# A change to a kernel

A Trainium2 kernel in raw Bass. Each change is traced through the code before it is run; then its result is given, and at the end why.

## The inputs

The reference program's inputs, by name, type and shape:

~~~text
x: float32 [3125, 128]
src: int32 [100000]
dst: int32 [100000]
edge_type_8: int32 [100000]
edge_weight1: float32 [100000, 1]
L0_gnn_W1l: float32 [128, 128]
L0_gnn_b1: float32 [128]
L0_gnn_W1r: float32 [128, 128]
L0_gnn_W2l: float32 [128, 128]
L0_gnn_b2: float32 [128]
L0_gnn_W2r: float32 [128, 128]
L1_gnn_q_w0: float32 [128, 128]
L1_gnn_q_b0: float32 [128]
L1_gnn_k_w0: float32 [128, 128]
L1_gnn_k_b0: float32 [128]
L1_gnn_v_w0: float32 [128, 128]
L1_gnn_v_b0: float32 [128]
L1_gnn_s_w0: float32 [128, 128]
L1_gnn_s_b0: float32 [128]
L1_gnn_q_w1: float32 [128, 128]
L1_gnn_q_b1: float32 [128]
L1_gnn_k_w1: float32 [128, 128]
L1_gnn_k_b1: float32 [128]
L1_gnn_v_w1: float32 [128, 128]
L1_gnn_v_b1: float32 [128]
L1_gnn_s_w1: float32 [128, 128]
L1_gnn_s_b1: float32 [128]
L2_gnn_Wq: float32 [128, 128]
L2_gnn_bq: float32 [128]
L2_gnn_Wk: float32 [128, 128]
L2_gnn_bk: float32 [128]
L2_gnn_Wv: float32 [128, 128]
L2_gnn_bv: float32 [128]
L2_gnn_Wo: float32 [128, 128]
L2_gnn_bo: float32 [128]
L2_gnn_edge_bias: float32 [8, 8]
L2_gnn_W1: float32 [128, 128]
L2_gnn_b1: float32 [128]
L2_gnn_W2: float32 [128, 128]
L2_gnn_b2: float32 [128]
L2_gnn_g1: float32 [128]
L2_gnn_be1: float32 [128]
L2_gnn_g2: float32 [128]
L2_gnn_be2: float32 [128]
L3_gnn_W1: float32 [128, 128]
L3_gnn_b1: float32 [128]
L3_gnn_W2: float32 [128, 128]
L3_gnn_b2: float32 [128]
~~~

## The kernel

This version passes the check below. Parts that the changes do not touch are left out, as marked.

~~~python
from contextlib import ExitStack
import concourse.bass as bass
from concourse import mybir
F32 = mybir.dt.float32
BF16 = mybir.dt.bfloat16
F8 = mybir.dt.float8e4
I32 = mybir.dt.int32
U8 = mybir.dt.uint8
ALU = mybir.AluOpType
ACT = mybir.ActivationFunctionType
AX = mybir.AxisListType
P = 128
N = 3125
E = 100000
D = 128
# ... lines 16 to 21 left out
NP = P
NODES = NP * NB
EVEN = 112
GROUP = 14
GROUPS = 56
# ... lines 27 to 38 left out
SHARE = 7
# ... lines 40 to 91 left out
BLOCKS = [(b, min(b + PER_BANK, NB)) for b in range(0, NB, PER_BANK)]
NBLK = len(BLOCKS)
PIECE = NB // PIECES
QBUF = 3
# ... lines 96 to 115 left out
def in_stages(phase, after=0):
# ... lines 117 to 121 left out
def out_last(phase, after=0):
# ... lines 123 to 127 left out
def ordered(phase, order, after=0):
# ... lines 129 to 147 left out
def gnn_kernel(nc, A):
    JOB, TAKEN, BY_VECTOR = job_plan()
    MARK = {}
# ... lines 151 to 155 left out
    with ctx:
        def sb(name, shape, dt=F32):
            return ctx.enter_context(nc.sbuf_tensor(name, shape, dt))
        def sem(name):
            return ctx.enter_context(nc.semaphore(name))
# ... lines 161 to 187 left out
        H = sb("H", [P, NB, D])
# ... lines 189 to 219 left out
        next_on = sb("next_on", [P, GROUPS], U8)
# ... lines 221 to 226 left out
        before = sb("before", [P, 1], I32)
# ... lines 228 to 285 left out
        GD, GS = GROUP * D, (GROUP + 1) * D
        far_q = {k: arena[:, WINDOW_AT:WINDOW_AT + GD].rearrange("p (j f) -> p j f", j=GROUP)
                 for k in range(PASSES) if KINDS[k] == ATT}
        dB = [work[:, b * GS:(b + 1) * GS] for b in range(2)]
        OS = work[:, 2 * GS:3 * GS]
        ODD_AT = 3 * GS
# ... lines 292 to 362 left out
        ua_flat = UA[:, :, :, :, :].rearrange("p b a h t -> p (b a h t)")
        cell_slice = ua_flat[:, 0:COPIES].bitcast(I32)
        cell_window = ua_flat[:, 32:32 + COPIES]
        cell_after = ua_flat[:, 64:64 + COPIES]
        cell_after_i = ua_flat[:, 96:96 + COPIES].bitcast(I32)
        firsts_i = ua_flat[0:FIRST_P, 128:128 + FIRSTS].bitcast(I32)
        first_at = ua_flat[0:FIRST_P, 144:144 + FIRSTS]
        slice_no = ua_flat[0:FIRST_P, 160:160 + FIRSTS]
        slice_no_i = ua_flat[0:FIRST_P, 176:176 + FIRSTS].bitcast(I32)
        node_no_i = ua_flat[:, 192:192 + NB].bitcast(I32)
        node_cell = ua_flat[:, 224:224 + NB]
        node_part = ua_flat[:, 256:256 + NB]
        node_part_i = ua_flat[:, 288:288 + NB].bitcast(I32)
        node_half = ua_flat[:, 320:320 + NB]
        sum_i = rden[:, :, :].rearrange("p i h -> p (i h)")[:, 0:NB].bitcast(I32)
        hot_at = head[:, 0:ROW_PICKS].bitcast(I32)
        hot_base = head[:, ROW_PICKS:2 * ROW_PICKS].bitcast(I32)
        hot_edge = tails[:, 2, 0:ROW_PICKS].bitcast(I32)
        ident_bf = carE[:, 0, 0:P // 2].bitcast(BF16)
        ones_sq = carE[:, 1, 0:P // 2].bitcast(BF16)
        def count_set(k, b):
            return count_sets[b % 2 if k == 0 else b % 3].bitcast(BF16).rearrange("p (t c) -> p t c", t=NB)
        def by_edge(a):
            return a.rearrange("p (f t) -> p t f", t=GROUP + 1)[:, 1:GROUP + 1, :]
        def column(a, t):
            return a.rearrange("p (f t) -> p f t", t=GROUP + 1)[:, :, t]
        banks_ps = ctx.enter_context(nc.psum_tensor("banks_ps", [P, 4 * 512], F32))
        bank = [banks_ps[:, b * 512:(b + 1) * 512] for b in range(4)]
        pair_ps = ctx.enter_context(nc.psum_tensor("pair_ps", [P, 4 * 512], F32))
        hist_ps, flag_ps = pair_ps[:, 0:512], pair_ps[:, 512:1024]
        iota_ps = flag_ps[:, 384:384 + LO]
        ebias_ps = flag_ps[:, 448:448 + HEADS * TYPES].rearrange("p (h k) -> p h k", k=TYPES)
        cin_ps, cout_ps = pair_ps[:, 1024:1536], pair_ps[:, 1536:2048]
        msg = banks_ps[:, 0:GS]
        prod = pair_ps[:, 0:GD].rearrange("p (j f) -> p j f", j=GROUP)
        next_q = pair_ps[:, GD:GS]
        crow_ps = [*bank, cin_ps]
        cells_ps = [(flag_ps if g < TURN else cout_ps)[:, 304:304 + COPIES] for g in range(COPIES)]
        def product_ps(k, b):
            return cin_ps if k == 0 or b % 2 == 0 else hist_ps
        picked_ps = [ps[:, 0:MAKE * P].rearrange("p (u e) -> p u e", u=MAKE) for ps in (cin_ps, cout_ps)]
        upright_ps = [ps[:, 0:MAKE * D].rearrange("p (j f) -> p j f", j=MAKE) for ps in (hist_ps, flag_ps)]
        LA_AT = 512
        LA = banks_ps[:, LA_AT:LA_AT + HEADS * (GROUP + 1)].rearrange("p (h t) -> p h t", h=HEADS)
# ... lines 407 to 412 stand in the diff
        s_weights = sem("weights_loaded")
        s_parts = sem("bias_parts_laid")
        s_const = sem("constants_made")
        s_zero = sem("constants_cleared")
        s_before = sem("before_loaded")
        s_flagT = sem("flags_transposed")
        s_vec = sem("vec_done")
        s_pe = sem("pe_jobs")
        s_act = sem("act_jobs")
        s_evict = sem("projections_taken")
        s_brows = sem("bias_rows_stored")
        s_brow = sem("bias_rows_spread")
        s_root = sem("roots_taken")
        s_norm = sem("norm_scaled")
        s_table = sem("tables_stored")
        s_idx = sem("indices_staged")
        s_land = [sem(f"rows_landed{s}") for s in range(RING)]
        s_window = [sem(f"windows_landed{s}") for s in range(2)]
        s_moved = sem("windows_moved_on")
        s_query = sem("edge_queries_landed")
        s_laid = sem("queries_laid")
        s_order = sem("order_checked")
        s_spilled = sem("unsorted_stored")
        s_other = sem("other_edges_loaded")
        s_rank = sem("rank_steps")
        s_row = sem("ranked_rows_laid")
        s_placed = sem("ranked_rows_stored")
        s_back = sem("sorted_edges_loaded")
        s_far = sem("far_windows_summed")
        s_on = sem("carried_on")
        s_store = [sem(f"rows_stored{o}") for o in range(OUT)]
        s_agg = sem("agg_groups")
        s_spread = sem("rows_spread")
        s_att = sem("att_steps")
        s_weigh = sem("weights_exped")
        s_rows = sem("att_rows_laid")
        s_hot = sem("hots_made")
        s_hist = sem("hist_groups")
        s_bias = sem("bias_steps")
        s_off = sem("offsets_summed")
        s_info = sem("node_info_stored")
        s_infold = sem("node_info_loaded")
        s_kvq = [sem(f"kvq_stored{i}") for i in range(QBUF)]
        s_turned = sem("pick_columns_turned")
# ... lines 457 to 510 left out
            turn, i = (g - ROW_FROM) // 2, (g - ROW_FROM) % 2
            return att_number(k) * ROW_PICKS + turn * ROW_TURN + i * ROW_SHARE[0]
        def hots_loaded(n):
            return 16 * (n // 2 + 1)
        def units_loaded(k, i):
            return 16 * (att_number(k) * len(range(i % UNIT_BUF, UNITS, UNIT_BUF)) + i // UNIT_BUF + 1)
        def made(k):
            return list(range(picks(k, GROUPS - 1)))
        def at(k, b):
            return k * NCB + b
        def batches(b):
            return range(b * PER_CBLOCK, CBLOCKS[b][1] // BATCH)
        def hist_group(n):
            b, i = divmod(n, PER_CBLOCK)
            g = (b - HIST_FROM) * HIST_EACH + i
            return g if b >= HIST_FROM and i < HIST_EACH and g < HGROUPS else None
        HIST_TO = HIST_FROM + HGROUPS // HIST_EACH
        def slots_stored(k, b):
            return 16 * (k * len(range(b % 2, NCB, 2)) + b // 2 + 1)
        def loaded_counts(b):
            return 16 * (b // 3 + 1)
        def step_of(u):
            return GROUP - 1 - u
        def made_group(k, g):
            return (GROUPS - PICK_FROM) * sum(bool(made(j)) for j in range(k)) + g - PICK_FROM
        def source_loads(k, g):
            return 16 * ((GROUPS - PICK_FROM) // 2 * sum(bool(made(j)) for j in range(k)) + (g - PICK_FROM) // 2 + 1)
        land_count = {}
        so_far = [0] * RING
        for pass_k in range(2, PASSES):
            for group in range(GROUPS):
                so_far[group % RING] += 16 * (GROUP - picks(pass_k, group) - row_picks(pass_k, group))
                land_count[pass_k, group] = so_far[group % RING]
        def landed(k, g):
            return land_count[k, g]
        def window_landed(k, span):
            return 16 * (att_number(k) * (SPANS // 2) + span // 2 + 1)
        def window_moved(k, g):
            return att_number(k) * (MOVES * SPANS) + g // SHARE * MOVES + g % SHARE
        def stored(k, g):
            return 16 * ((k - 2) * (GROUPS // OUT + g % OUT) + g // OUT)
        def scanned(k, g):
            return sum(KINDS[j] == MAX for j in range(k)) * GROUPS + g + 1
# ... lines 554 to 560 stand in the diff
        far_base = {k: per_att(k, lambda j: 2) for k in range(PASSES)}
        def after_a(k, g, i):
            first = A_STEPS[k] * g + B_STEPS * (g - 1)
            if isinstance(g, int) and g == 0:
                first = 0
            if isinstance(g, int) and g == GROUPS - 1 and i > 1:
                first += B_STEPS
            return first + att_base[k] + i
        def after_b(k, g, i):
            if isinstance(g, int) and g == GROUPS - 2:
                return (GROUPS - 1) * A_STEPS[k] + 1 + B_STEPS * g + att_base[k] + i
            na = GROUPS if isinstance(g, int) and g == GROUPS - 1 else g + 2
            return na * A_STEPS[k] + B_STEPS * g + att_base[k] + i
        W_ORDER = ["L0_gnn_W1l", "L0_gnn_W1r", "L0_gnn_W2l", "L0_gnn_W2r",
                   "L1_gnn_k_w0", "L1_gnn_v_w0", "L1_gnn_q_w0", "L1_gnn_s_w0",
                   "L1_gnn_k_w1", "L1_gnn_v_w1", "L1_gnn_q_w1", "L1_gnn_s_w1",
                   "L2_gnn_Wk", "L2_gnn_Wv", "L2_gnn_Wq", "L2_gnn_Wo", "L2_gnn_W1", "L2_gnn_W2",
                   "L3_gnn_W1", "L3_gnn_W2"]
        B_ORDER = ["L0_gnn_b1", "L0_gnn_b2", "L2_gnn_bo", "L2_gnn_b2", "L3_gnn_b1", "L3_gnn_b2",
                   "L1_gnn_k_b0", "L1_gnn_v_b0", "L1_gnn_q_b0", "L1_gnn_s_b0",
                   "L1_gnn_k_b1", "L1_gnn_v_b1", "L1_gnn_q_b1", "L1_gnn_s_b1",
                   "L2_gnn_bk", "L2_gnn_bv", "L2_gnn_bq"]
        FIRST_BIAS = {2: "L1_gnn_k_b0", 3: "L1_gnn_k_b1", 4: "L2_gnn_bk"}
        AFFINE = ["L2_gnn_g1", "L2_gnn_be1", "L2_gnn_g2", "L2_gnn_be2"]
        wi = {n: i for i, n in enumerate(W_ORDER)}
        bi = {n: i for i, n in enumerate(B_ORDER)}
        colb = sb("colb", [P, 1])
        N_WEIGHTS = len(W_ORDER) + len(B_ORDER) + len(AFFINE) + 2
        def cin_count(k):
            return k - 1
        def table_count(k):
            return 16 * NBLK * sum(KINDS[j] == MAX for j in range(k + 1))
        def kvq_stores(b):
            return 2
        def kvq_count(k, b):
            mine = range(b % QBUF, NBLK, QBUF)
            return 16 * (att_number(k) * sum(kvq_stores(i) for i in mine) + sum(kvq_stores(i) for i in mine if i <= b))
        def node_count(k, b):
            return 16 * (BLOCKS[b][1] - BLOCKS[b][0]) * (k + 1)
        def slot_out(k, g):
            return out_att[:, g % OUT, :, :] if KINDS[k] == ATT else out_plain
        block = ctx.enter_context(nc.Block())
        @block.vector
        def _(v):
            done = [0]
            def step(ins, mark=None):
                done[0] += 1
                ins.then_inc(s_vec, 1)
                v.wait_ge(s_vec, done[0])
                if mark:
                    MARK[mark] = done[0]
# ... lines 612 to 616 left out
            def spread(a, b, last=D):
                b0, b1 = BLOCKS[b]
                return a[0:NP, b0:b1].unsqueeze(2).to_broadcast([NP, b1 - b0, last])
# ... lines 620 to 649 left out
            def rank_edges():
# ... lines 651 to 658 left out
                with v.Fori(0, P) as j:
# ... lines 660 to 665 left out
                    with v.Fori(0, STEPS // SEVERAL) as a:
                        mine = bass.ds(a * SEVERAL, SEVERAL)
                        n = at + a * 3 + 2
                        counted(v.tensor_tensor(below, bound[:, mine].unsqueeze(2).to_broadcast(wide),
                                                other.unsqueeze(1).to_broadcast(wide), ALU.is_gt), n + 1)
# ... lines 671 to 759 left out
            step(v.tensor_copy(tails[:, 1, :], small[:, 1:2].to_broadcast([P, P])))
            step(v.tensor_copy(tails[:, 0, :], small[:, 3:4].to_broadcast([P, P])), "whole")
# ... lines 762 to 771 left out
            step(v.tensor_tensor(typef, dstf, dstf[:, 0:1].to_broadcast([P, STEPS]), ALU.is_equal))
# ... lines 773 to 781 left out
            step(v.tensor_tensor(ahead, by_window, by_window[:, :, 0:1].to_broadcast([P, STEPS // SPAN, SPAN]),
# ... lines 783 to 789 left out
            step(v.tensor_scalar(next_on[:, 1:GROUPS], moved, 0.0, None, ALU.is_gt))
# ... lines 791 to 798 left out
            def flatten_cells(j):
# ... lines 800 to 802 left out
                step(v.tensor_tensor(rel_i[:, 0:n, :], raw[:, g0:g1, :],
                                     cell_window[:, g0:g1].unsqueeze(2).to_broadcast([P, n, SLICE]), ALU.subtract))
# ... lines 805 to 811 left out
            def cell_hots(n):
# ... lines 813 to 817 left out
                for hot, tab, no, width in ((lo_hot, lo_tab, lo_no, P), (key_hot, key_tab, key_no, KEYS)):
                    wide = [P, RUNS, width, RUN]
                    ins = v.tensor_tensor(hot[n % 2], tab[:, mine].rearrange("p (h c) -> p h c", c=RUN).unsqueeze(2)
                                          .to_broadcast(wide), no.unsqueeze(1).to_broadcast(wide), ALU.is_equal)
# ... lines 822 to 901 left out
            def take_block_apart(k, b):
# ... lines 903 to 909 left out
                rows3 = H[:, b0:b1, :]
                rest = work[:, REST_AT:REST_AT + (b1 - b0) * D].rearrange("p (i f) -> p i f", f=D)
                step(v.tensor_copy(parts3[:, 0, b0:b1, :], rows3))
                step(v.tensor_tensor(rest, rows3, parts3[:, 0, b0:b1, :], ALU.subtract))
# ... lines 914 to 921 left out
            def hots(g):
                mine = slice(g * HEDGES, (g + 1) * HEDGES)
                ready(s_hist, g)
                for part, hot, width in ((0, hot_lo, LO), (1, hot_hi, HI)):
                    wide = [P, HPAIRS, width, PAIR]
                    v.tensor_tensor(hot[:, g % 2, :, :, :],
                                    lohi[:, part, mine].rearrange("p (j e) -> p j e", e=PAIR).unsqueeze(2)
                                    .to_broadcast(wide),
                                    lo_no[:, 0:width, 0:PAIR].unsqueeze(1).to_broadcast(wide),
                                    ALU.is_equal).then_inc(s_hot, 1)
            def edge_bias(g, part):
# ... lines 933 to 935 left out
                if part == 0:
                    v.tensor_tensor(hot_ty[:, :, :],
                                    typef[:, first:first + GROUP].unsqueeze(2).to_broadcast([P, GROUP, TYPES]),
                                    iota_ps[:, 0:TYPES].unsqueeze(1).to_broadcast([P, GROUP, TYPES]),
                                    ALU.is_equal).then_inc(s_bias, 1)
                elif part == 1:
                    v.tensor_tensor(bias_k,
                                    hot_ty.unsqueeze(2).to_broadcast([P, GROUP, HEADS, TYPES]),
                                    ebias_ps.unsqueeze(1).to_broadcast([P, GROUP, HEADS, TYPES]),
# ... lines 945 to 947 left out
            def part_a(k, g):
                s, b, first = g % RING, g % 2, g * GROUP
                n = 0
                def chain(ins):
                    nonlocal n
                    n += 1
                    ins.then_inc(s_att, 1)
                    v.wait_ge(s_att, after_a(k, g, n))
                wide = [P, GROUP, D]
                v.wait_ge(s_laid, g + (att_number(k) * GROUPS + 1))
                chain(v.copy_predicated(prod, late[:, first:first + GROUP].unsqueeze(2).to_broadcast(wide),
                                        next_q.unsqueeze(1).to_broadcast(wide)))
                if g + 1 < GROUPS:
                    move_on(k, g + 1)
                else:
                    part_b(k, g - 1)
                split_units(k, g)
                v.wait_ge(s_land[s], landed(k, g))
                if row_picks(k, g):
                    v.wait_ge(s_row_laid, row_pick(k, g) + row_picks(k, g))
                chain(v.tensor_tensor(prod, prod, ring[:, s, :, 0:D], ALU.mult))
                scores = UA[:, b, 1, :, 1:GROUP + 1].rearrange("p h j -> p j h")
                chain(v.tensor_reduce(scores, prod.rearrange("p j (h c) -> p j h c", c=CH), AX.X, ALU.add))
                if k == 4:
                    v.wait_ge(s_bias_in[g % BIAS_BUF], 16 * (g // BIAS_BUF + 1))
                    chain(v.tensor_tensor(scores, scores, bias_in[:, g % BIAS_BUF, :, :], ALU.add))
                chain(v.tensor_tensor_scan(flat(MS[:, s, :, :]), flat(fences[:, b, :, :]), flat(UA[:, b, 1, :, :]), 0.0,
                                           ALU.add, ALU.max))
                chain(v.tensor_tensor(UA[:, b, 0, :, 1:GROUP + 1], MS[:, s, :, 0:GROUP],
                                      fences[:, b, :, 1:GROUP + 1], ALU.add))
                chain(v.tensor_tensor(DE[:, b, :, :, :], UA[:, b, :, :, 1:GROUP + 1],
                                      MS[:, s, :, 1:GROUP + 1].unsqueeze(1).to_broadcast([P, 2, HEADS, GROUP]),
                                      ALU.subtract))
                assert n == A_STEPS[k]
            def split_units(k, g):
                if g >= len(UNITS_AT):
                    return
                if k == 2 and g == 0:
                    v.wait_ge(s_bias_kept, 16)
                for i in range(sum(UNITS_AT[:g]), sum(UNITS_AT[:g + 1])):
                    t0, t1 = i * UNIT, min((i + 1) * UNIT, NB)
                    rest = units[:, i % UNIT_BUF, 0:t1 - t0, :]
                    v.wait_ge(s_unit[i % UNIT_BUF], units_loaded(k, i))
                    for a in range(3):
                        part = row_parts(k, a, t0, t1)
                        ins = v.tensor_copy(part, rest)
                        if a < 2:
                            step(ins)
                            step(v.tensor_tensor(rest, rest, part, ALU.subtract))
                    ins.then_inc(s_split, 1)
            def move_on(k, g):
                if g % SHARE == 0:
                    return
# ... lines 1001 to 1007 stand in the diff
            def part_b(k, g):
                s, b = g % RING, g % 2
                n = 0
                def chain(ins):
                    nonlocal n
                    n += 1
                    ins.then_inc(s_att, 1)
                    v.wait_ge(s_att, after_b(k, g, n))
                v.wait_ge(s_weigh, g * 3 + (weigh_base[k] + 3))
                v.wait_ge(s_on, g + (att_number(k) * GROUPS + 1))
                chain(v.tensor_tensor_scan(flat(LS[:, s, :, :]), flat(LD[:, b, :, :]), flat(LA), 0.0,
                                           ALU.mult, ALU.add))
                vals = ring[:, s, :, D:2 * D].rearrange("p j (h c) -> p j h c", c=CH)
                wts = LA[:, :, 1:GROUP + 1].rearrange("p h j -> p j h").unsqueeze(3).to_broadcast(
# ... lines 1022 to 1028 stand in the diff
                        v.wait_ge(s_rows, rows_base[k] + 2 * g)
                    chain(v.tensor_tensor_scan(OS[:, cols], dB[b][:, cols], msg_half, 0.0, ALU.mult, ALU.add))
                assert n == B_STEPS
            def carry_scan(k):
                v.wait_ge(s_cin, cin_count(k))
                turned = cin_ps[:, 0:3 * P].rearrange("p (a q) -> p a q", a=3)
                if KINDS[k] == MAX:
                    step(v.tensor_tensor_scan(carT[:, 0, :], fenceT[:, :], turned[:, 0, :], NEG, ALU.add, ALU.max))
                else:
                    m = carT[:, 1, :]
                    step(v.tensor_tensor_scan(m, fenceT[:, :], turned[:, 1, :], 0.0, ALU.add, ALU.max))
                    step(v.tensor_copy(carE[:, 0, 0:1], fenceT[:, 0:1]))
                    step(v.tensor_tensor(carE[:, 0, 1:P], m[:, 0:P - 1], fenceT[:, 1:P], ALU.add))
                    step(v.tensor_tensor(carE[:, 0, :], carE[:, 0, :], m, ALU.subtract))
                    step(v.tensor_tensor(carE[:, 1, :], turned[:, 1, :], m, ALU.subtract), f"carry_in{k}")
                    v.wait_ge(s_cexp, att_number(k) + 1)
                    for i in (0, 2):
                        step(v.tensor_tensor(carT[:, i, :], turned[:, i, :], carE[:, 1, :], ALU.mult))
                        step(v.tensor_tensor_scan(carT[:, i, :], carE[:, 0, :], carT[:, i, :], 0.0,
                                                  ALU.mult, ALU.add))
                for i in (0, 1, 2) if KINDS[k] == ATT else (0,):
                    by_max = KINDS[k] == MAX or i == 1
                    step(v.memset(tails[:, i, 0:1], NEG if by_max else 0.0))
                    step(v.tensor_tensor(tails[:, i, 1:P], carT[:, i, 0:P - 1], (contF if by_max else contT)[:, 1:P],
                                         ALU.add if by_max else ALU.mult), f"carry{k}")
            def join_heads(k):
                v.wait_ge(s_cout, k - 1)
                if KINDS[k] != ATT:
                    v.wait_ge(s_head, 16 * (k - 1))
                    step(v.tensor_tensor(head[:, 0:D], head[:, 0:D], cout_ps[:, 0:D], ALU.max), f"head{k}")
                    return
                before_o, before_m, before_l = (cout_ps[:, i * P:(i + 1) * P].rearrange("p (h c) -> p h c", c=CH)
                                                for i in range(3))
                mx, dn = head[:, D:D + HEADS], head[:, D + HEADS:AW]
                wide = [P, HEADS, CH]
                step(v.tensor_copy(head_w[:, 2, :], before_m[:, :, 0]))
                v.wait_ge(s_head, 16 * (k - 1))
                step(v.tensor_tensor(head_w[:, 0, :], mx, head_w[:, 2, :], ALU.max))
                step(v.tensor_tensor(head_w[:, 1, :], mx, head_w[:, 0, :], ALU.subtract))
                step(v.tensor_tensor(head_w[:, 2, :], head_w[:, 2, :], head_w[:, 0, :], ALU.subtract), f"head_in{k}")
                v.wait_ge(s_hexp, att_number(k) + 1)
                old, new = head_w[:, 2, :], head_w[:, 1, :]
                vals = head[:, 0:D].rearrange("p (h c) -> p h c", c=CH)
                more = tails[:, 0, :].rearrange("p (h c) -> p h c", c=CH)
                step(v.tensor_tensor(vals, vals, new.unsqueeze(2).to_broadcast(wide), ALU.mult))
                step(v.tensor_tensor(more, before_o, old.unsqueeze(2).to_broadcast(wide), ALU.mult))
# ... lines 1075 to 1106 left out
            def run_pass(k):
# ... lines 1108 to 1112 left out
                else:
# ... lines 1114 to 1119 left out
                    step(v.tensor_copy(tails[:, 0, :], column(OS, GROUP)))
                    for i, a in ((1, MS), (2, LS)):
                        step(v.tensor_copy(tails[:, i, :].rearrange("p (h c) -> p h c", c=CH),
                                           a[:, (GROUPS - 1) % RING, :, GROUP].unsqueeze(2).to_broadcast([P, HEADS, CH])),
# ... lines 1124 to 1160 left out
                step(v.tensor_scalar(has, deg, 1.0, None, ALU.min))
                step(v.tensor_scalar(tmp_n, deg, 1.0, None, ALU.max))
                step(v.reciprocal(tmp_n, tmp_n))
                step(v.tensor_tensor(per_degree, tmp_n, has, ALU.mult))
            def joined(k, b, name):
                v.wait_ge(s_node[b], node_count(k, b))
                rows3 = tiles(node_rows(k), b)
                if KINDS[k] == SUM:
                    step(v.tensor_tensor(rows3, rows3, spread(per_degree, b), ALU.mult))
                    v.wait_ge(s_act, job_end(f"xw{k}", b))
                    step(v.tensor_tensor(rows3, rows3, tiles(KN, b), ALU.add), f"{name}_{b}")
                else:
                    step(v.tensor_tensor(rows3, rows3, spread(has, b), ALU.mult))
                    step(v.tensor_tensor(rows3, rows3, tiles(H, b), ALU.add), f"{name}_{b}")
            def attended(k, b, mark=None):
                b0, b1 = BLOCKS[b]
                v.wait_ge(s_node[b], node_count(k, b))
                rows3 = tiles(node_rows(k), b)
                r3 = rden[0:NP, b0:b1, :]
                dens = rows3[:, :, D + HEADS:AW]
                if k == 4:
                    step(v.tensor_scalar(dens, dens, 1e-16, None, ALU.add))
                step(v.reciprocal(r3, dens))
                step(v.tensor_tensor(r3, r3, spread(has, b, HEADS), ALU.mult))
                vals = rows3[:, :, 0:D].rearrange("p i (h c) -> p i h c", c=CH)
                step(v.tensor_tensor(vals, vals, r3.unsqueeze(3).to_broadcast([NP, b1 - b0, HEADS, CH]), ALU.mult),
                     mark)
            def projected(k, name, b, n_w):
                b0, b1 = BLOCKS[b]
                used = kvq_count(k, b) - 16 * kvq_stores(b)
                if b == 0:
                    v.wait_ge(s_brow, 16 * (att_number(k) + 1))
                if used:
                    v.wait_ge(s_kvq[b % QBUF], used)
                for i in range(b0, b1):
                    j = JOB[name, b][0] + i - b0
                    ps = bank[j % 4][0:NP, :]
                    v.wait_ge(s_pe, j + 1)
                    if n_w == 4:
                        v.tensor_tensor(KN[0:NP, i, :], ps[:, 3 * D:4 * D], bias_row[0:NP, 3 * D:4 * D], ALU.add)
                    v.tensor_tensor(kvq[:, b % QBUF, i - b0, :], ps[:, 0:3 * D], bias_row[0:NP, 0:3 * D],
                                    ALU.add).then_inc(s_evict, 1)
                v.wait_ge(s_evict, job_end(name, b))
# ... lines 1204 to 1209 stand in the diff
                j = JOB[name, b][0]
                v.wait_ge(s_pe, j + 1)
                ps = bank[j % 4][0:NP, 0:(b1 - b0) * D].rearrange("p (i f) -> p i f", f=D)
                v.tensor_tensor(tiles(dst, b), ps, tiles(residual, b), ALU.add).then_inc(s_evict, 1)
                v.wait_ge(s_evict, TAKEN[j])
            def plus(dst, a, b, mark=None):
                step(v.tensor_tensor(dst, dst, a, ALU.add), mark)
            v.wait_ge(s_cells, 1)
            cells_pass()
            for stage, b in ordered("sage1", (0, 1)):
                if stage == 0:
                    joined(0, b, "lin0")
                else:
                    take_block_apart(1, b)
            v.wait_ge(s_brows, 16)
            counts_pass()
            fence_flags()
            for stage, b in ordered("sage2", (3, 2, 1, 0, 4)):
                if stage == 0:
                    joined(1, b, "lin1")
                elif stage == 1:
                    v.wait_ge(s_relu, NBLK + b + 1)
                    plus(tiles(XR, b), tiles(H, b), b)
                    moments("in2", XR, b)
                elif stage == 2:
                    inverse_root("in2", b, True)
                elif stage == 4:
                    projected(2, "qkvs2", b, 4)
                    if b == NBLK - 1:
                        clear_carries(2, "qkvs2")
            run_pass(2)
            carry_scan(2)
            join_heads(2)
            for stage, b in out_last("conv1"):
                if stage == 0:
                    attended(2, b)
                    plus(tiles(node_rows(2), b)[:, :, 0:D], tiles(KN, b), b, f"in3_{b}")
                elif stage == 1:
                    projected(3, "qkvs3", b, 4)
                    if b == NBLK - 1:
                        clear_carries(3, "qkvs3")
            run_pass(3)
            carry_scan(3)
# ... lines 1253 to 1267 left out
            step(v.tensor_tensor(xr3, xr3, affine[0:NP, 3, :].unsqueeze(1).to_broadcast([NP, NB, D]), ALU.add))
# ... lines 1269 to 1305 left out
        def _(act):
# ... lines 1307 to 1320 left out
            def rectified_sum(name, b, dst):
                act.wait_ge(s_vec, MARK[f"{name}_{b}"])
                rows3 = dst[0:NP, BLOCKS[b][0]:BLOCKS[b][1], :]
                act.activation(rows3, rows3, ACT.Relu).then_inc(s_relu, 1)
            def lay_counts(n):
# ... lines 1326 to 1331 left out
                for i in range(2):
                    first = WIN * (n % PER_CBLOCK * BATCH + i * each)
                    ins = act.copy(count_set(0, b)[:, :, first:first + WIN * each].rearrange(
# ... lines 1335 to 1337 left out
            def lay_tables(j):
                g0, g1 = j * TURN, min((j + 1) * TURN, COPIES)
                act.wait_ge(s_turn, j + 1)
                act.copy(lo_tab[:, g0 * P:g1 * P], cin_ps[:, 0:(g1 - g0) * P])
                act.copy(key_tab[:, g0 * P:g1 * P], cout_ps[:, 0:(g1 - g0) * P]).then_inc(s_tabs, 1)
            def lay_slots(k, b):
# ... lines 1344 to 1346 left out
                act.copy(slot_rows[b % 2], cout_ps[0:CHALF, 0:2 * WIN * D]).then_inc(s_slot, 1)
            def cells_pass():
                act.wait_ge(s_turned, 1)
                act.copy(columns_turned, cin_ps[0:PICKED // 2, 0:2 * P].rearrange("p (a e) -> p a e", a=2))\
                    .then_inc(s_turned_sb, 1)
                for j in range(CROW_PIECES):
                    n = min(PIECE_CELLS + 1, CELLS - j * PIECE_CELLS)
                    act.wait_ge(s_crow, j + 1)
                    if j >= 2:
                        act.wait_ge(s_vec, MARK[f"same{j - 2}"])
                    act.copy(crow[:, j % 2, 0:n], crow_ps[j][:, 0:n]).then_inc(s_crow_sb, 1)
                for b in range(2):
                    lay_tables(b)
                    for n in batches(b):
                        lay_counts(n)
                for j in range(2, TURNS):
                    lay_tables(j)
                for b in range(2, NCB):
                    for n in batches(b):
                        lay_counts(n)
                    lay_slots(0, b - 2)
                lay_slots(0, NCB - 2)
                lay_slots(0, NCB - 1)
            def take_root(name, b):
                b0, b1 = BLOCKS[b]
                act.wait_ge(s_vec, MARK[f"var_{name}_{b}"])
                act.activation(root[0:NP, b0:b1], var[0:NP, b0:b1], ACT.Sqrt).then_inc(s_root, 1)
            def scale_rows(name, b):
                act.wait_ge(s_vec, MARK[f"rinv_{name}_{b}"])
                for i in range(*BLOCKS[b]):
                    ins = act.activation(H[0:NP, i, :], XR[0:NP, i, :], ACT.Relu, bias=shift[0:NP, i:i + 1],
                                         scale=rinv[0:NP, i:i + 1])
                ins.then_inc(s_norm, 1)
                scaled[0] += 1
                NORM[name, b] = scaled[0]
            def stage_far(k, s, first):
                act.copy(near_idx[:, s, 0, :], src_i[:, bass.ds(first, GROUP)]).then_inc(s_idx, 1)
                act.activation(near_idx[:, s, 1, :], dst_i[:, bass.ds(first, GROUP)], ACT.Copy)\
                    .then_inc(s_idx, 1)
            def weigh(k, b, g):
                act.wait_ge(s_att, after_a(k, g, A_STEPS[k]))
                act.activation(LD[:, b, :, 1:GROUP + 1], DE[:, b, 0, :, :], ACT.Exp).then_inc(s_weigh, 1)
                act.activation(dB[b].rearrange("p (h c t) -> p h c t", h=HEADS, c=CH)[:, :, :, 1:GROUP + 1],
                               DE[:, b, 0, :, :].unsqueeze(2).to_broadcast([P, HEADS, CH, GROUP]), ACT.Exp)\
# ... lines 1391 to 1396 stand in the diff
                if not (isinstance(g, int) and g >= GROUPS - 2):
                    carry_on(s, 1 - b)
                act.wait_ge(s_store[b], store_done)
                act.copy(out_att[:, b, :, D:AW].rearrange("p j (a h) -> p j a h", a=2),
                         MLS[:, s, :, :, 1:GROUP + 1].rearrange("p a h j -> p j a h")).then_inc(s_rows, 1)
                for j0, j1 in HALVES if isinstance(g, int) and g == GROUPS - 1 else [(0, GROUP)]:
                    act.copy(out_att[:, b, j0:j1, 0:D], by_edge(OS)[:, j0:j1, :]).then_inc(s_rows, 1)
            def lay_pick(k, s, j, n, it=0, each=0):
                act.wait_ge(s_row_pick, it * each + (n + 1))
                act.copy(ring[:, s, j, :], row_ps).then_inc(s_row_laid, 1)
                if n + 2 < (att_number(k) + 1) * ROW_PICKS:
                    sent = it * each + (n + 2 - att_number(k) * ROW_PICKS)
                    act.dma_start(row_hot[n % 2][0:NP, :],
                                  row_hots[bass.ds(sent * (HOT_ROWS * P), NB * NP * P), 0].rearrange("(p e) -> p e", p=NP))                        .then_inc(s_hots[n % 2], 16)
            def lay_fences(b, g):
                act.copy(fences[:, b, :, :],
                         flags[:, bass.ds(g, 1), :].to_broadcast([P, HEADS, GROUP + 1]))
            def last_max(s, b):
                act.copy(UA[:, b, 1, :, 0], MS[:, (s - 1) % RING, :, GROUP])
            def lay_queries(k, s, b, g):
                first_of = g // SHARE + 1 if g else 0
                if g == 0 or g % SHARE == SHARE - 1 and g + 1 < GROUPS:
                    act.wait_ge(s_window[first_of % 2], window_landed(k, first_of))
                last_max(s, b)
                lay_fences(b, g)
                rows3 = window[:, g // SHARE % 2, :, :]
                if g % SHARE:
                    act.wait_ge(s_moved, window_moved(k, g))
                act.copy(next_q, rows3[:, 1, :])
                act.copy(prod, rows3[:, 0, :].unsqueeze(1).to_broadcast([P, GROUP, D])).then_inc(s_laid, 1)
            def lay_far(k, s, b, g):
                last_max(s, b)
                lay_fences(b, g)
                act.wait_ge(s_query, (g + (att_number(k) * GROUPS + 1)) * (16 * GROUP))
                act.copy(prod, far_q[k]).then_inc(s_laid, 1)
            def begin_carry(k):
                weigh(k, 0, 0)
                act.wait_ge(s_vec, MARK[f"cleared{k}"])
                carry_on(RING - 1, 0)
            def weigh_last(k):
                weigh(k, (GROUPS - 1) % 2, GROUPS - 1)
                carry_on((GROUPS - 2) % RING, (GROUPS - 1) % 2)
            def near_pass(k):
                lay_queries(k, 0, 0, 0)
                begin_carry(k)
                lay_queries(k, 1, 1, 1)
                for g in range(GROUPS):
                    if g + 2 < GROUPS:
                        weigh(k, (g + 1) % 2, g + 1)
                        lay_queries(k, (g + 2) % RING, g % 2, g + 2)
                        if row_picks(k, g + 2) == 2:
                            lay_pick(k, (g + 2) % RING, GROUP - 1, row_pick(k, g + 2) + 1)
                    if g + 1 == GROUPS:
                        weigh_last(k)
                    lay_rows(k, g % RING, g % 2, g, stored(k, g))
                    if ROW_FROM <= g + RING < GROUPS:
                        lay_pick(k, g % RING, GROUP - row_picks(k, g + RING), row_pick(k, g + RING))
            def lay_picks(k, g, it=0):
                for i in range(row_picks(k, g)):
                    lay_pick(k, g % RING, GROUP - row_picks(k, g) + i, row_pick(k, g) + i, it, ROW_FROM // 2 * ROW_TURN)
            def far_pass(k):
                for s in range(RING):
                    stage_far(k, s, s * GROUP)
                lay_far(k, 0, 0, 0)
                begin_carry(k)
                lay_far(k, 1, 1, 1)
                def far_group(s, b, g, store_done, g0, it=0):
                    weigh(k, 1 - b, g + 1)
                    lay_far(k, (s + 2) % RING, b, g + 2)
                    lay_rows(k, s, b, g, store_done)
                    lay_picks(k, g0 + RING, it)
                    stage_far(k, s, (g + RING) * GROUP)
                for g in range(ROW_FROM):
                    far_group(g % RING, g % OUT, g, stored(k, g), g)
                with act.Fori(0, FAR_TURNS) as it:
                    for i in range(ROW_FROM):
                        far_group(i % RING, i % OUT, it * ROW_FROM + (ROW_FROM + i),
                                  it * (16 * ROW_FROM // OUT) + stored(k, ROW_FROM + i), ROW_FROM + i, it)
                for g in range((FAR_TURNS + 1) * ROW_FROM, GROUPS):
                    if g + 1 == GROUPS:
                        weigh_last(k)
                    if g + 2 < GROUPS:
                        weigh(k, (g + 1) % 2, g + 1)
                        lay_far(k, (g + 2) % RING, g % 2, g + 2)
                    lay_rows(k, g % RING, g % 2, g, stored(k, g))
                    if g + RING < GROUPS:
                        lay_picks(k, g + RING)
                        stage_far(k, g % RING, (g + RING) * GROUP)
            def run_pass(k):
                if KINDS[k] == ATT:
                    with act.If(slow > 0):
                        far_pass(k)
                    with act.Else():
                        near_pass(k)
                    return
                act.wait_ge(s_act, job_end({5: "up4", 6: "lin5"}[k], NBLK - 1))
                if k == 5:
                    act.wait_ge(s_evict, job_end("down4", NBLK - 1))
                number_tiles(k, PICK_FROM)
                number_tiles(k, PICK_FROM + 1)
                for g in range(GROUPS + 1):
                    if g:
                        lay_sums(k, g - 1)
                    if g < GROUPS:
                        act.copy(decay_plain.rearrange("p (f t) -> p f t", t=GROUP + 1),
                                 flags[:, g, :].unsqueeze(1).to_broadcast([P, D, GROUP + 1]))
                        act.wait_ge(s_land[g % RING], landed(k, g))
                        landed_to = GROUP - picks(k, g)
                        act.copy(by_edge(msg)[:, 0:landed_to, :], ring_plain[:, g % RING, 0:landed_to, :])
                        if picks(k, g):
                            act.wait_ge(s_upright, made_group(k, g) + 1)
                            act.copy(by_edge(msg)[:, landed_to:GROUP, :], upright_ps[g % 2])
                        act.copy(column(msg, 0), column(sums_plain, GROUP) if g else zero_bf[:, 0:D])\
# ... lines 1510 to 1512 left out
            def lay_sums(k, g):
# ... lines 1514 to 1519 left out
                for j0, j1 in HALVES if g == GROUPS - 1 else [(0, GROUP)]:
                    act.copy(out_plain[:, j0:j1, :], by_edge(sums_plain)[:, j0:j1, :]).then_inc(s_rows, 1)
# ... lines 1522 to 1607 left out
        def _(pe):
# ... lines 1609 to 1618 left out
            def linear(name, b, xt, w_at, xt_name, b_at=None):
                b0, b1 = BLOCKS[b]
                ps = open_bank(JOB[name, b][0])[0:NP, 0:(b1 - b0) * D]
                if b_at is not None:
                    pe.matmul(ps.rearrange("p (i f) -> p i f", f=D), ones_bf[:, 0:NP],
                              brow3[:, b_at, :].unsqueeze(1).to_broadcast([3, b1 - b0, D]), start=True, stop=False)
# ... lines 1625 to 1776 left out
            def slot_linear(k, b):
# ... lines 1778 to 1782 left out
                for r in range(WIN):
                    for h in range(2):
                        c0, c1 = h * CHALF, min((h + 1) * CHALF, n)
                        column = (2 * r + h) * D
                        ins = pe.matmul(cout_ps[0:c1 - c0, column:column + D], running[b % 2][:, r, c0:c1],
# ... lines 1788 to 1922 left out
        def _(sp):
# ... lines 1924 to 1950 left out
            for i, n in enumerate(B_ORDER):
                sp.dma_start(brow[:, i, :], A[n].unsqueeze(0)).then_inc(s_weights, 16)
# ... lines 1953 to 1957 left out
            sp.dma_start(colb[:, :], A["L2_gnn_b1"].unsqueeze(1), allow_slow_non_contiguous=True)\
# ... lines 1959 to 2010 left out
            def clear_hots(h):
                first = h * HOT_ROWS * P
                zeros = LD[:, :, :, :].rearrange("p b h t -> p (b h t)")[:, 0:NB * P // 20].bitcast(U8)
                sp.dma_start(row_hots[first:first + NB * NP * P, 0].rearrange("(p r e) -> p r e", p=NP, r=5),
                             zeros[0:NP, :].unsqueeze(1).to_broadcast([NP, 5, NB * P // 5])).then_inc(s_zeroed, 16)
# ... lines 2016 to 2043 left out
            def store_kvq(k, name):
                for b, (b0, b1) in enumerate(BLOCKS):
                    rows3 = kvq[:, b % QBUF, 0:b1 - b0, :]
                    queries = rows3[:, :, 2 * D:3 * D]
                    done = s_kvq[b % QBUF]
                    sp.wait_ge(s_evict, job_end(name, b))
                    sp.dma_start(block_of(table[k], b), rows3[:, :, 0:2 * D]).then_inc(done, 16)
# ... lines 2051 to 2112 left out
        def _(pool):
# ... lines 2114 to 2151 left out
            def run_pass(k):
# ... lines 2153 to 2173 left out
                with pool.Else():
                    fetch_window(k, 0)
                    for g in range(GROUPS):
                        s, first = g % RING, g * GROUP
                        if g >= RING:
                            pool.wait_ge(s_att, after_b(k, g - RING, B_STEPS - 1))
# ... lines 2180 to 2183 left out
            def take_block_apart(b):
                b0, b1 = BLOCKS[b]
                pool.wait_ge(s_norm, 3 * NBLK + b + 1)
                rows3 = H[:, b0:b1, :]
# ... lines 2188 to 2190 left out
                pool.tensor_copy(parts3[:, 0, b0:b1, :], rows3).then_inc(s_apart, 1)
                pool.wait_ge(s_apart, 5 * b + 1)
                pool.tensor_tensor(rest, rows3, parts3[:, 0, b0:b1, :], ALU.subtract).then_inc(s_apart, 1)
# ... lines 2194 to 2284 left out
~~~

## The check

Each version is built for the chip and then run in the instruction-level simulator with its race detector on. The run must end, and the outputs must be finite and agree with the reference within bounds. A version can fail by a data race, a semaphore race, a deadlock, NaN or inf, wrong values, a read of memory that it has not written, or a refusal by the build. The simulator fills memory that was never written with NaN and refuses most reads of bytes that still belong to an earlier tile.

## Change 1, to the kernel above

~~~diff
--- before.py
+++ after.py
@@ -407,6 +407,7 @@
         row_ps = bank[0][:, 0:2 * D]
         HALF = GS // 2
         msg_half = banks_ps[:, 2 * 512:2 * 512 + HALF]
+        moves_on = banks_ps[:, 2 * 512 + HALF:2 * 512 + HALF + GROUPS].bitcast(I32)
         s_x = [sem(f"x_loaded{b}") for b in range(NBLK)]
         s_spare = sem("spare_rows_filled")
         s_edges = sem("edges_loaded")
@@ -554,7 +555,7 @@
         def per_att(k, each):
             return sum(each(j) for j in range(k) if KINDS[j] == ATT) * GROUPS
         A_STEPS = {k: 6 + (k == 4) for k in range(PASSES)}
-        B_STEPS = 7
+        B_STEPS = 6
         att_base = {k: per_att(k, lambda j: A_STEPS[j] + B_STEPS) for k in range(PASSES)}
         weigh_base = {k: per_att(k, lambda j: 3) for k in range(PASSES)}
         rows_base = {k: per_att(k, lambda j: 2) + scanned(k, -1) + k - 2 for k in range(PASSES)}
@@ -1001,7 +1002,7 @@
                 rows3, left, n = window[:, g // SHARE % 2, :, :], QROWS - g % SHARE, window_moved(k, g)
                 if n > 1:
                     v.wait_ge(s_moved, n - 1)
-                v.copy_predicated(rows3[:, 0:left, :], next_on[:, g:g + 1].unsqueeze(2).to_broadcast([P, left, D]),
+                v.copy_predicated(rows3[:, 0:left, :], moves_on[:, g:g + 1].unsqueeze(2).to_broadcast([P, left, D]),
                                   rows3[:, 1:1 + left, :]).then_inc(s_moved, 1)
             def flat(a):
                 return a.rearrange("p h t -> p (h t)")
@@ -1022,7 +1023,8 @@
                     [P, GROUP, HEADS, CH])
                 for i in range(2):
                     cols, heads = slice(i * HALF, (i + 1) * HALF), slice(i * HEADS // 2, (i + 1) * HEADS // 2)
-                    chain(v.tensor_copy(column(msg_half, 0), column(OS[:, cols], GROUP)))
+                    if i:
+                        chain(v.tensor_copy(column(msg_half, 0), column(OS[:, cols], GROUP)))
                     chain(v.tensor_tensor(by_edge(msg_half).rearrange("p j (h c) -> p j h c", c=CH),
                                           vals[:, :, heads, :], wts[:, :, heads, :], ALU.mult))
                     if g and i == 0:
@@ -1204,6 +1206,7 @@
             def clear_carries(k, name):
                 v.wait_ge(s_evict, job_end(name, NBLK - 1))
                 step(v.memset(LA, 0.0))
+                step(v.tensor_copy(moves_on[:, 1:GROUPS], next_on[:, 1:GROUPS]))
                 step(v.memset(work[:, 0:3 * GS], 0.0), f"cleared{k}")
             def with_residual(name, dst, residual, b):
                 b0, b1 = BLOCKS[b]
@@ -1391,6 +1394,7 @@
                     .then_inc(s_weigh, 1)
             def carry_on(s, to):
                 act.activation(LA[:, :, 1:GROUP + 1], DE[:, to, 1, :, :], ACT.Exp).then_inc(s_weigh, 1)
+                act.copy(column(msg_half, 0), column(OS[:, 0:HALF], GROUP))
                 act.copy(LA[:, :, 0], LS[:, s, :, GROUP]).then_inc(s_on, 1)
             def lay_rows(k, s, b, g, store_done):
                 act.wait_ge(s_att, after_b(k, g, B_STEPS))
~~~

### Trace

1. Hunks in order.
- H1: `moves_on`, an I32 view of `banks_ps` columns from `1024 + HALF`, `GROUPS` wide.
- H2: `B_STEPS` 7 to 6; touches `att_base`, `after_a`, `after_b`, `s_att`.
- H3: `move_on` reads its predicate from `moves_on` (PSUM) instead of `next_on` (SBUF, U8).
- H4: `part_b` drops the carry copy into `column(msg_half, 0)` for `i == 0`.
- H5: `clear_carries` copies `next_on[:, 1:GROUPS]` to `moves_on`.
- H6: ScalarE `carry_on` writes `column(msg_half, 0)` from `OS[:, 0:HALF]` before the `s_on` increment.

2. Layout. GS = 15·128 = 1920, HALF = 960. `msg_half` is columns 1024..1983: all of bank 2, and bank 3 up to its column 447. `moves_on` is 1984..2039, inside 2048, in bank 3. `column(msg_half, 0)` is 64 columns of step 15, from 1024 to 1969, so it spans banks 2 and 3. `LA` starts at 512, bank 1. `msg_half` and `moves_on` share no byte but do share bank 3.

3. Legality and first write. H5 writes a 4-byte dtype to PSUM on VectorE, as the Trainium skill (PSUM — Partial Sum Buffer) requires. `copy_predicated` in `move_on` has one PSUM input; `window` takes DMA landings, so it is SBUF. Column 0 is unwritten, but `if g % SHARE == 0: return` covers g = 0. Reads of columns 1..55 follow a `step`. `v.wait_ge(s_evict, job_end(name, NBLK - 1))` puts H5 after the projection matmuls into `bank[j % 4]`. Closed.

4. Counts. `part_b` now chains: scan 1, `i = 0` two, `i = 1` three, total 6, equal to `B_STEPS`. For k = 2: `after_a(2,0,6)` = 6, `after_a(2,1,6)` = 12, `after_b(2,0,6)` = 18, `after_a(2,2,1)` = 12 + 6 + 1 = 19. Consistent. Pool's `after_b(k, g - RING, B_STEPS - 1)` is step 5, the `i = 1` multiply, still the last reader of `ring`. The removed chain carried only its own `s_att` wait.

5. Data order of H6. In `lay_rows(g)`, `act.wait_ge(s_att, after_b(k, g, B_STEPS))` precedes `carry_on`, so `OS` is final and the last scan has finished reading `msg_half`. For the first trip, `begin_carry` waits `MARK[f"cleared{k}"]`, so `OS` is zeroed. For the last, `weigh_last` waits `after_a(k, 55, 6)`, and `part_b(54)` runs inside `part_a(55)` before that count. The value copied is the one the removed copy read.

6. Consumer side. `part_b(g)` waits `s_on >= g + 1`, incremented by the next copy, `act.copy(LA[:, :, 0], ...)`, not by the new one. The Trainium skill (PSUM — Partial Sum Buffer) states the ScalarE queue is strict FIFO; the code leans on that through an increment on a later engine instruction. This is a lesser risk.

7. Bank 3: is the ScalarE write ordered against `move_on`'s read of `moves_on`? The counts of step 4 give the VectorE order A0, A1, B0, A2, B1, ..., with the caller loop left out. `part_a(g)` runs `v.wait_ge(s_laid, g + ...+ 1)`, one chained `copy_predicated`, then `move_on(k, g + 1)`.

8. First trips, k = 2. ScalarE: `lay_queries(0)`, `weigh(0)` waits `s_att >= 6`, `carry_on`, `lay_queries(1)`. `move_on(1)` lies in A0 after chain step 1 and is not chained itself, but later VectorE steps bring the count to 6, so it precedes. `move_on(2)` lies in A1 behind `s_laid >= 2`, incremented after `carry_on`. Both are ordered.

9. Loop trip g = 0 of `near_pass`: `weigh(1)` waits 12; `lay_queries(2)` increments `s_laid` to 3; `lay_rows(0)` waits `s_att >= 18`, then `carry_on` writes banks 2 and 3. VectorE, after step 18, enters A2: `s_laid >= 3` is already met, step 19, then `move_on(3)` reads bank 3. Its further wait, `v.wait_ge(s_moved, n - 1)`, counts VectorE's own increments. ScalarE waits on `s_moved` for g = 3 only in `lay_queries(3)`, a trip later. `s_on` is first awaited in B1, after A2. Nothing orders the two; both start just after step 18.

10. Middle trip g = 20: `carry_on` after B20 against `move_on(23)` in A22, 23 % 7 = 2, the same pattern. Trips with (g + 3) % 7 == 0 skip it. Last: `lay_rows(53)` meets A55, which has no `move_on`. `far_pass` has the same ScalarE order; whether `move_on` is guarded there is not printed otherwise.

11. Was bank 3 shared before? The old `move_on` touched SBUF only, and the old `carry_on` touched bank 1 only, so the pairing is new. The Trainium skill (PSUM — Partial Sum Buffer) states that two engines on one bank and quadrant collide even at disjoint columns; both accesses cover all 128 partitions. A2's step 19 uses `pair_ps` and does not conflict.

12. Weighing. Build, counts and initialisation close in steps 3 to 5. The unordered ScalarE write and VectorE read of bank 3 appear at the first attention pass, trip g = 0, and recur on most trips whatever the schedule. It ranks above the FIFO question of step 6. The forecast is a PSUM bank conflict reported as a data race.

Verdict before the run: it fails with a data race (chance of passing: 12 in 100).

### Result

The version failed with a data race.

~~~text
PsumBankConflict: PSUM bank conflict (core 0): DVE READ(banks_ps) and the earlier Activation WRITE(banks_ps) both use PSUM bank 3, partitions 0-31, and nothing orders them: the earlier instruction is Activation instruction #474 and engine DVE is only synchronized with Activation instructions through #472.
Prior Instruction I-14690 : ACT TensorCopy out=[dt.float32@banks_ps_set+1024:[[2048, 128], [15, 64]]] in=[dt.float32@work_set+3854:[[8192, 128], [15, 64]]] 
Current Instruction I-2499 : DVE CopyPredicated wait:S[windows_moved_on]>=2 out=[dt.float32@arena_set+10752:[[12800, 128], [1, 640]]] in=[dt.int32@banks_ps_set+1987:[[2048, 128], [0, 5], [0, 128]], dt.float32@arena_set+10880:[[12800, 128], [1, 640]]]  update:S[windows_moved_on]++1
~~~

## Trying a fix

Step 9 found it. The DVE read at `banks_ps` 1987 (1984 + 3) is `move_on(3)`; the ScalarE write at 1024, step 15, count 64, is `carry_on`. Moving `moves_on` beside `next_q`, seeded after `s_laid`, keeps both moves of work and puts it under existing waits.

~~~diff
--- before.py
+++ after.py
@@ -408,5 +408,5 @@
         HALF = GS // 2
         msg_half = banks_ps[:, 2 * 512:2 * 512 + HALF]
-        moves_on = banks_ps[:, 2 * 512 + HALF:2 * 512 + HALF + GROUPS].bitcast(I32)
+        moves_on = pair_ps[:, GS:GS + GROUPS].bitcast(I32)
         s_x = [sem(f"x_loaded{b}") for b in range(NBLK)]
         s_spare = sem("spare_rows_filled")
@@ -957,4 +957,6 @@
                 wide = [P, GROUP, D]
                 v.wait_ge(s_laid, g + (att_number(k) * GROUPS + 1))
+                if g == 0:
+                    step(v.tensor_copy(moves_on[:, 1:GROUPS], next_on[:, 1:GROUPS]))
                 chain(v.copy_predicated(prod, late[:, first:first + GROUP].unsqueeze(2).to_broadcast(wide),
                                         next_q.unsqueeze(1).to_broadcast(wide)))
@@ -1207,5 +1209,4 @@
                 v.wait_ge(s_evict, job_end(name, NBLK - 1))
                 step(v.memset(LA, 0.0))
-                step(v.tensor_copy(moves_on[:, 1:GROUPS], next_on[:, 1:GROUPS]))
                 step(v.memset(work[:, 0:3 * GS], 0.0), f"cleared{k}")
             def with_residual(name, dst, residual, b):
~~~

Columns 1920 to 1975 of `pair_ps` share a bank with `prod` and `next_q`. ScalarE rewrites that bank only after the previous `part_a`, and VectorE reads it only after `s_laid`, so seed and `move_on` are ordered. `s_att` counts stay the same; the seed's `s_vec` step moves into `part_a`, as `split_units` already does. The main risks are a left-out user of those columns and the ScalarE carry copy, now reached on every trip. Chance of passing: 85 in 100.

The patched version passed the check.

The run confirms the pair is gone and the seed's place accepted; the patched version was not run on a chip. The patch cures the fault and gives up no part of the change. Two words of the forecast are too wide: "every trip" is false, since `g >= GROUPS - 2` skips `carry_on` and `weigh_last` supplies one, and "only after `s_laid`" fails outside the groups, where `join_heads` reads that bank after `s_cout`. That no left-out line disturbs columns 1920 to 1975 while the predicate is in use cannot be read from the printed code; it rests on the run.

## Why change 1 failed

The rule is in the Trainium skill (PSUM — Partial Sum Buffer): two engines may not access one bank and quadrant unordered, even at disjoint columns. Before the change VectorE wrote the carry column itself and the predicate was `next_on` in SBUF. The page reports a collision error and mostly wrong data for a colliding read; on a chip the predicate read by `move_on` is therefore at risk whenever the two overlap.

The trace in hindsight. Step 9 decided it, and the message confirms the pair. Step 7 took the order A0, A1, B0, A2 from `after_a` and `after_b`, since the caller loop is left out, and the reported pair fits it. Step 3 inferred that `window` is SBUF; the message places it in `arena`. Step 5's `after_a(k, 55, 6)` is wrong for k = 4: `weigh` waits for `A_STEPS[k]`, which is 7 there, and its conclusion holds all the same. Two remarks of step 9 are too wide. B0 already waits for `s_on >= 1`; what is first awaited in B1 is the increment that follows this trip's carry copy. Nor need `s_laid >= 3` be met when VectorE enters A2, but that increment comes before the carry copy, so waiting for it does not order the pair. Step 10's remark on `far_pass` rests on left-out lines, and the message does not settle it. The doubt of step 6, a copy covered by the increment on the next ScalarE copy, stands unchanged in the patched version, so the checker accepts it; that settles nothing about the chip.

To carry over. When a change places a new PSUM view or moves a PSUM access to another engine, compute the bank of every column touched and the quadrants of its partitions. For each access to the same bank and quadrant by a different engine, find the semaphore that orders the pair, even where the bytes are disjoint.
